# A change to a kernel

A Trainium2 kernel in raw Bass. Each change is traced through the code before it is run; then its result is given, and at the end why.

## The inputs

From the reference program:

~~~python
kernel_name = 'mk_adaln_d1_jaxref_r4_9f3fa3'
~~~

The reference program's inputs, by name, type and shape:

~~~text
L0_attn_x: float32 [1, 4096, 256]
L0_attn_mem: float32 [64, 256]
L0_attn_wq: float32 [256, 256]
L0_attn_wk: float32 [256, 256]
L0_attn_wv: float32 [256, 256]
L0_attn_wo: float32 [256, 256]
L0_attn_w1: float32 [1024, 256]
L0_attn_b1: float32 [1024]
L0_attn_w2: float32 [256, 1024]
L0_attn_b2: float32 [256]
L0_attn_lin1: float32 [256, 256]
L0_attn_lin2: float32 [256, 256]
L0_attn_alpha: float32 []
L0_attn_theta: float32 []
L0_ffn_wg: float32 [64, 256]
L0_ffn_shared_w1: float32 [1536, 256]
L0_ffn_shared_w2: float32 [256, 768]
L0_ffn_expert_w1: float32 [64, 1536, 256]
L0_ffn_expert_w2: float32 [64, 256, 768]
L0_c: float32 [1, 256]
L0_wmod: float32 [256, 1536]
~~~

## The kernel

This version passes the check below. Parts that the changes do not touch are left out, as marked.

~~~python
from contextlib import ExitStack
import concourse.bass as bass
from concourse import mybir
F32 = mybir.dt.float32
F32R = mybir.dt.float32r
BF16 = mybir.dt.bfloat16
I32 = mybir.dt.int32
U32 = mybir.dt.uint32
ALU = mybir.AluOpType
ACT = mybir.ActivationFunctionType
AX = mybir.AxisListType.X
P = 128
D = 256
DC = D // P
HID = 1024
HC = HID // P
HEADS = 4
DH = D // HEADS
MEM = 64
TOKENS = 4096
TILES = TOKENS // P
CH = 512
TPC = CH // P
CHUNKS = TOKENS // CH
E = 64
TOPK = 8
FFN = 768
FC = FFN // P
# ... lines 29 to 36 left out
def wait_past(engine, sem, value):
    if isinstance(value, int) and value <= 0:
        return
    engine.wait_ge(sem, value)
# ... lines 41 to 43 left out
def flat(a):
    names = "abcd"[:len(a.shape) - 1]
    return a.rearrange(f"p {' '.join(names)} -> p ({' '.join(names)})")
def mm_split(nc, out, w, x, first, last):
    pairs = ((w[0], x[0]), (w[0], x[1]), (w[1], x[0]))
    for i, (a, b) in enumerate(pairs):
        ins = nc.tensor.matmul(out, a, b, start=first and i == 0, stop=last and i == 2, skip_group_check=True)
    return ins
# ... lines 52 to 76 left out
def shared_buffers(nc, ctx, inner):
    def sb(where, name, shape, dt=F32):
        return where.enter_context(nc.sbuf_tensor(name, shape, dt))
# ... lines 80 to 85 stand in the diff
        "b2c": sb(inner, "b2c", [P, DC]),
    }
def cut(pair, *at):
    return tuple(t[at] for t in pair)
def memory_stage(nc, T, buf, psum, S):
    with ExitStack() as ctx:
        def sb(name, shape, dt=F32):
            return ctx.enter_context(nc.sbuf_tensor("a_" + name, shape, dt))
        def split(name, shape):
            return sb(name + "_high", shape, F32R), sb(name + "_low", shape, F32R)
        w1T, w2T, mod, ident, b1c, b2c = (buf[k] for k in ("w1T", "w2T", "mod", "ident", "b1c", "b2c"))
        wqk = sb("wqk", [P, 2, DC, D])
        wv = split("wv", [P, DC, D])
        woT = sb("woT", [P, DC, D])
        w2n = split("w2n", [P, DC, HID])
        b1row = sb("b1row", [P, HID])
# ... lines 102 to 104 left out
        keep = sb("keep", [P, 1])
        step = sb("step", [P, 1])
        cond = sb("cond", [P, DC])
# ... lines 108 to 114 stand in the diff
        dW1T = sb("dW1T", [P, DC, HID])
        dW2 = sb("dW2", [P, DC, HID])
# ... lines 117 to 123 stand in the diff
        half = sb("half", [P, TILES])
        x_in = [sb(f"x_in{p}", [P, D]) for p in range(2)]
        xn = sb("xn", [P, D])
        xm = sb("xm", [P, D])
# ... lines 128 to 135 stand in the diff
        npeak = sb("npeak", [P, HEADS])
        psums = sb("psums", [P, HEADS])
        prec = sb("prec", [P, HEADS])
        table = sb("table", [P, 1])
        prob = sb("prob", [P, HEADS, 2 * P])
        probT = sb("probT", [P, HEADS, 2, P])
# ... lines 142 to 149 stand in the diff
        hT = split("hT", [P, HC, P])
        pred = sb("pred", [P, D])
        e = sb("e", [P, D])
        es = split("e", [P, D])
        eT = split("eT", [P, DC, P])
        dz = sb("dz", [P, HID])
        dzs = split("dz", [P, HID])
        wmod = [t[:].rearrange("p a b -> p (a b)").rearrange("p (k n) -> p k n", k=DC) for t in (logit, prob)]
# ... lines 158 to 163 stand in the diff
            return psum[b][:, 0:n]
        def mm(out, lhsT, rhs, first, last):
            return nc.tensor.matmul(out, lhsT, rhs, start=first, stop=last, skip_group_check=True)
# ... lines 167 to 169 left out
        CLEARED = E // (TILES // 2)
        def known(n, least):
            return not isinstance(n, int) or n >= least
        x_rows = T["x"]
        x_chunks = T["x"].rearrange("(c t p) d -> c p t d", p=P, t=TPC)
        block = ctx.enter_context(nc.Block())
        @block.sync
        def _(sp):
            sp.dma_start(cond[:], T["c"]).then_inc(S("cond_in"), 16)
            sp.dma_start(x_in[0][P - MEM:P, :], T["mem"]).then_inc(S("mem_in"), 16)
            for j in range(3):
                sp.dma_start(wmod[j], T["wmod"][:, :, j * CH:(j + 1) * CH]).then_inc(S("wmod_in"), 16)
            sp.dma_start(wqk[:], T["wqkT"]).then_inc(S("wqk_in"), 16)
            sp.dma_start(wv_raw, T["wvT"]).then_inc(S("wv_in"), 16)
            sp.dma_start(dW1T[:], T["w1T"]).then_inc(S("w1_in"), 16)
# ... lines 185 to 191 left out
            for c in range(CHUNKS):
                wait_past(sp, S("stats"), c - PRE + 1)
                sp.dma_start(x_pre[c % PRE], x_chunks[c]).then_inc(S(f"x_pre{c}"), 16)
            sp.wait_ge(S("stats"), CHUNKS)
            for k in range(DC):
                sp.dma_start(again[k][:], T["w1T"][:, k, :]).then_inc(S("w1_again"), 16)
            for name, into in (("b2c", b2c), ("b1c", b1c), ("alpha", alpha), ("theta", theta)):
                sp.dma_start(into[:], T[name]).then_inc(S("small_in"), 16)
            def step(n, p):
                sp.wait_ge(S("xn"), n) if known(n, 1) else sp.wait_ge(S("xm"), 1)
                sp.dma_start(x_in[p][:], x_rows[bass.ds((n + 1) * P, P), :]).then_inc(S(f"x_in{p}"), 16)
                keep_xT(n)
                keep_swaT(n - 1)
            def keep_xT(n):
                if known(n, 1):
                    sp.wait_ge(S("xT"), n + 1)
                    sp.dma_start(T["xT"][bass.ds((n - 1) * P, P), :], flat(xT[:])).then_inc(S("xT_out"), 16)
            def keep_swaT(n):
                if known(n, 1):
                    sp.wait_ge(S("swaT"), n + 1)
                    sp.dma_start(T["swaT"][bass.ds((n - 1) * P, P), :], flat(swaT[:])).then_inc(S("swaT_out"), 16)
            def clear_slots(i):
                part = bass.ds(i * CLEARED, CLEARED)
                for half, rows in enumerate((P, CAP_B)):
                    sp.dma_start(slots[half * P:half * P + rows, part, :],
                                 fill[0:rows, half, :].unsqueeze(1).to_broadcast([rows, CLEARED, ROW]))\
# ... lines 218 to 222 left out
            for half, rows in enumerate((P, CAP_B)):
                sp.dma_start(T["out"][TOKENS + half * P:TOKENS + half * P + rows, :], fill[0:rows, half, 0:D])\
# ... lines 225 to 238 left out
            sp.wait_ge(S("swaT_out"), 16 * TILES)
        @block.gpsimd
        def _(pool):
# ... lines 242 to 253 stand in the diff
                prev = 1 - own
                a = masks[:, m, own * P:(own + 1) * P]
                pool.affine_select(out=a, in_=a, compare_op=ALU.is_ge, fill=NEG, base=0,
                                   pattern=[[-1, P]], channel_multiplier=1)
                b = masks[:, m, prev * P:(prev + 1) * P]
# ... lines 259 to 261 left out
            pool.memset(masks[:, 0, P:2 * P], NEG)
            pool.memset(masks[:, 0, 0:P - MEM], NEG)
            pool.memset(masks[:, 1, 0:P - MEM], NEG).then_inc(S("masks"), 1)
# ... lines 265 to 278 left out
            pool.tensor_tensor(flat(w2n[1][:]), flat(w2n_raw[:]), flat(w2n[0][:]).bitcast(F32), ALU.subtract)\
# ... lines 280 to 288 left out
            def body(n, more):
# ... lines 290 to 292 left out
                pool.wait_ge(S("sg"), n + 1)
                wait_past(pool, S("hT_mm"), 2 * n)
                wait_past(pool, S("h_low"), n)
                pool.tensor_tensor(h[:], zb[:], sg[:], ALU.mult).then_inc(S("h"), 1)
# ... lines 297 to 300 left out
                pool.tensor_tensor(gp[:], h[:], sg[:], ALU.mult).then_inc(S("h_sg"), 1)
                pool.wait_ge(S("h_sg"), n + 1)
                pool.tensor_tensor(sg[:], h[:], sg[:], ALU.add).then_inc(S("h_plus"), 1)
                pool.wait_ge(S("h_plus"), n + 1)
                pool.tensor_tensor(gp[:], sg[:], gp[:], ALU.subtract).then_inc(S("gp"), 1)
# ... lines 306 to 321 left out
        def _(act):
            act.wait_ge(S("cond_in"), 16)
            act.activation(cond_s[:], cond[:], ACT.Sigmoid).then_inc(S("cond_s"), 1)
            def weight_high(name, raw, high):
                act.wait_ge(S(name + "_in"), 16)
                act.copy(flat(high[:]), flat(raw)).then_inc(S("w_high"), 1)
            def turned(n):
                act.wait_ge(S("xT_mm"), n + 1)
                wait_past(act, S("qk_mm"), n)
                wait_past(act, S("xT_out"), (n - 1) * 16)
                act.copy(flat(xT[:]), bank(6, D)).then_inc(S("xT"), 1)
                wait_past(act, S("z_mm"), 2 * n)
                act.copy(flat(xTs[0][:]), bank(6, D)).then_inc(S("xT_high"), 1)
            def error_high(m):
                act.wait_ge(S("e"), m + 1)
                wait_past(act, S("dW_mm"), 8 * m)
                act.copy(es[0][:], e[:]).then_inc(S("e_high"), 1)
                act.wait_ge(S("eT_mm"), m + 1)
                wait_past(act, S("dh_mm"), 2 * m)
                act.copy(flat(eT[0][:]), bank(2, D)).then_inc(S("eT_high"), 1)
                wait_past(act, S("swaT_out"), (m - 1) * 16)
                act.copy(flat(swaT[:]), psum[2][:, D:2 * D]).then_inc(S("swaT"), 1)
            def dz_high(m):
                wait_past(act, S("dW_mm"), 8 * m)
                for g in range(2):
# ... lines 347 to 356 stand in the diff
                if not known(n, 1):
                    act.wait_ge(S("ones"), 1)
                act.activation(table[:], ones[:, 0:1], ACT.Exp)
# ... lines 360 to 365 left out
                act.wait_ge(S("zb"), 2 * n + 2)
                wait_past(act, S("gp"), n)
                act.activation(sg[:], zb[:], ACT.Sigmoid).then_inc(S("sg"), 1)
                if known(n, 1):
# ... lines 370 to 372 left out
                act.copy(xms[p][0][:], xm[:]).then_inc(S("xm_high"), 1)
                act.wait_ge(S("h"), n + 1)
                act.copy(hsp[p][0][:], h[:]).then_inc(S("h_high"), 1)
                act.wait_ge(S("probT_mm"), 2 * n + 2)
                wait_past(act, S("o_mm"), n)
                act.copy(flat(probT[:, 2:4, :, :]), bank(2)).then_inc(S("probT_hi"), 1)
                for g in range(2):
                    act.wait_ge(S("hT_mm"), 2 * n + g + 1)
                    wait_past(act, S("pred_mm"), n)
                    act.copy(flat(hT[0][:, 4 * g:4 * g + 4, :]), bank(3 + g)).then_inc(S("hT_high"), 1)
# ... lines 383 to 387 left out
                act.copy(swa[:], psum[7][:, D:2 * D]).then_inc(S("swa"), 1)
            weight_high("wv", wv_raw, wv[0])
            weight_high("w1", dW1T[:], w1T[0])
# ... lines 391 to 404 left out
            for i, grad in enumerate((dW2, dW1T)):
                act.wait_ge(S("dW"), 8 * LAST + 4 * (i + 1))
                act.activation(flat(grad[:]), flat(grad[:]), ACT.Copy, scale=step[:, 0:1]).then_inc(S("stepped"), 1)
            for g in range(4):
                if g == 2:
                    for k in range(DC):
                        act.wait_ge(S("w1_new"), k + 1)
                        act.copy(w1T[0][:, k, :], dW1T[:, k, :]).then_inc(S("w_high"), 1)
                act.wait_ge(S("w2T_mm"), g + 1)
                act.copy(flat(w2T[0][:, 2 * g:2 * g + 2, :]), bank(g)).then_inc(S("w_high"), 1)
        @block.vector
        def _(dve):
# ... lines 417 to 453 left out
            def deviations():
                dve.wait_ge(S("stats"), CHUNKS)
# ... lines 456 to 462 left out
            dve.wait_ge(S("masks"), 1)
            def normalise(n, p, loads):
# ... lines 465 to 467 left out
                dve.tensor_scalar(xn[:], x_in[p][:], moments[:, bass.ds(m, 1), 0], rstd[:, bass.ds(m, 1)],
                                  ALU.subtract, ALU.mult).then_inc(S("xn"), 1)
            def turned_low(n):
                dve.wait_ge(S("xT_high"), n + 1)
                wait_past(dve, S("z_mm"), 2 * n)
                dve.tensor_tensor(flat(xTs[1][:]), bank(6, D), flat(xTs[0][:]).bitcast(F32), ALU.subtract)\
                   .then_inc(S("xT_low"), 1)
            def error_low(m):
                dve.wait_ge(S("e_high"), m + 1)
                wait_past(dve, S("dW_mm"), 8 * m)
                dve.tensor_tensor(es[1][:], e[:], es[0][:].bitcast(F32), ALU.subtract).then_inc(S("e_low"), 1)
# ... lines 479 to 481 left out
                dve.tensor_tensor(flat(eT[1][:]), bank(2, D), flat(eT[0][:]).bitcast(F32), ALU.subtract)\
                   .then_inc(S("eT_low"), 1)
            def grad_z(m):
# ... lines 485 to 487 left out
                for g in range(2):
                    dve.wait_ge(S("dh_mm"), 2 * m + g + 1)
                    dve.tensor_tensor(dz[:, g * CH:(g + 1) * CH], bank((7, 0)[g]), gp[:, g * CH:(g + 1) * CH],
                                      ALU.mult).then_inc(S("dz"), 1)
                for g in range(2):
                    dve.wait_ge(S("dz_high"), 2 * m + g + 1)
                    c = slice(g * CH, (g + 1) * CH)
                    dve.tensor_tensor(dzs[1][:, c], dz[:, c], dzs[0][:, c].bitcast(F32), ALU.subtract)\
                       .then_inc(S("dz_low"), 1)
            def gather_dW(m, js):
                for j in js:
                    into = dW2 if j < 4 else dW1T
                    part = into[:, (j % 4) // 2, (j % 2) * CH:(j % 2 + 1) * CH]
                    dve.wait_ge(S("dW_mm"), 8 * m + j + 1)
# ... lines 502 to 514 stand in the diff
                    statistics(range(0, 2))
                for s in range(HEADS):
                    wait_past(dve, S("prob_exp"), n)
                    wait_apart(dve, S("s_mm"), 2 * n + s // 2 + 1, S("passed_dve"))
                    ins = dve.tensor_tensor_reduce(
                        out=logit[:, s, :], in0=psum[3 + s // 2][:, (s % 2) * D:(s % 2 + 1) * D], in1=masks[:, mask, :],
                        scale=float(DH) ** -0.5, scalar=-3e38, op0=ALU.add, op1=ALU.max, accum_out=peak[:, s:s + 1])
# ... lines 522 to 525 left out
                if not known(n, 1):
                    statistics(range(2, 4))
                for g in range(2):
                    dve.wait_ge(S("z_mm"), 2 * n + g + 1)
                    wait_past(dve, S("h"), n)
                    dve.tensor_tensor(zb[:, g * CH:(g + 1) * CH], bank(5 + g), b1row[:, g * CH:(g + 1) * CH], ALU.add)\
                       .then_inc(S("zb"), 1)
# ... lines 533 to 535 left out
                if not known(n, 1):
                    statistics(range(4, CHUNKS))
# ... lines 538 to 540 left out
                if known(n, 1):
                    if isinstance(n, int) and n == 1:
# ... lines 543 to 545 left out
                dve.tensor_tensor(xms[p][1][:], xm[:], xms[p][0][:].bitcast(F32), ALU.subtract)\
                   .then_inc(S("xm_low"), 1)
                if known(n, 1):
# ... lines 549 to 551 left out
                dve.tensor_copy(flat(probT[:, 0:2, :, :]), bank(1)).then_inc(S("probT_lo"), 1)
# ... lines 553 to 564 left out
                dve.tensor_copy(flat(oT[:]), bank(5, D)).then_inc(S("oT"), 1)
# ... lines 566 to 577 left out
                if not known(n, 1):
                    dve.tensor_tensor(e[:], pred[:], swa[:], ALU.subtract).then_inc(S("e_raw"), 1)
                    dve.wait_ge(S("e_raw"), 1)
                    dve.memset(e[0:P - MEM, :], 0.0).then_inc(S("e"), 1)
                else:
                    dve.tensor_tensor(e[:], pred[:], swa[:], ALU.subtract).then_inc(S("e"), 1)
# ... lines 584 to 609 left out
            dve.tensor_scalar(db[:], bank(4, HC + DC), step[:, 0:1], None, ALU.mult).then_inc(S("db"), 1)
# ... lines 611 to 615 left out
            for g in range(4):
# ... lines 617 to 623 left out
                dve.tensor_tensor(flat(w2T[1][:, 2 * g:2 * g + 2, :]), bank(g),
                                  flat(w2T[0][:, 2 * g:2 * g + 2, :]).bitcast(F32), ALU.subtract).then_inc(S("w_low"), 1)
            dve.wait_ge(S("b_new"), 1)
        @block.tensor
        def _(pe):
# ... lines 629 to 638 left out
            def turn_x(n):
                pe.wait_ge(S("xm"), n + 1)
                wait_past(pe, S("dW"), 8 * n - 10)
                if isinstance(n, int) and n == 1:
                    pe.wait_ge(S("zb"), 2)
# ... lines 644 to 654 left out
            def backward(m):
                pe.wait_ge(S("eT_low"), m + 1)
                if not known(m, 1):
                    pe.wait_ge(S("w2n_low"), 1)
                for g in range(2):
                    for k in range(DC):
                        ins = mm_split(nc, bank((7, 0)[g]), cut(eT, slice(None), k, slice(None)),
                                       cut(w2n, slice(None), k, slice(g * CH, (g + 1) * CH)), k == 0, k == DC - 1)
                    ins.then_inc(S("dh_mm"), 1)
            def gradient(m, p, tail=False):
# ... lines 665 to 667 left out
                for j in range(4):
# ... lines 669 to 672 left out
                    mm_split(nc, bank(DW_BANK[j]), cut(es, slice(None), slice((j // 2) * P, (j // 2 + 1) * P)),
                             cut(hsp[p], slice(None), slice((j % 2) * CH, (j % 2 + 1) * CH)), True, True)\
                        .then_inc(S("dW_mm"), 1)
                pe.wait_ge(S("xm_low"), m + 1)
                for j in range(4, 8):
                    if j < 6 and not tail:
                        pe.wait_ge(S("zb"), 2 * n + j - 3)
                    g = j - 4
                    pe.wait_ge(S("dz_low"), 2 * m + g % 2 + 1)
                    if j == 6:
                        pe.wait_ge(S("dz"), 2 * m + 2)
# ... lines 684 to 689 stand in the diff
                    pe.wait_ge(S("wqk_in"), 16)
                pe.wait_ge(S("xT"), n + 1)
                wait_past(pe, S("dW"), 8 * n - 8)
                for j in range(4):
                    for k in range(DC):
                        ins = mm(psum[0][:, j * P:(j + 1) * P], wqk[:, j // 2, k, (j % 2) * P:(j % 2 + 1) * P],
                                 xT[:, k, :], k == 0, k == DC - 1)
                ins.then_inc(S("qk_mm"), 1)
# ... lines 698 to 701 left out
                for k in range(DC):
                    ins = mm_split(nc, bank(1, D), cut(xTs, slice(None), k, slice(None)),
                                   cut(wv, slice(None), k, slice(None)), k == 0, k == DC - 1)
# ... lines 705 to 721 stand in the diff
                pe.wait_ge(S("prob"), n + 1)
                for g in range(2):
                    wait_past(pe, S("dW"), 8 * n - 7 + g)
# ... lines 725 to 742 left out
                for s in range(HEADS):
                    hd = HEAD_AT[s]
                    for t in range(2):
                        ins = mm(psum[5][(hd % 2) * DH:(hd % 2 + 1) * DH, (hd // 2) * P:(hd // 2 + 1) * P],
                                 v[:, t, hd * DH:(hd + 1) * DH], probT[:, s, t, :], t == 0, t == 1)
                ins.then_inc(S("o_mm"), 1)
                wait_past(pe, S("dW"), 8 * n - 1)
                for k in range(HC):
                    if k % 4 == 0:
                        pe.wait_ge(S("hT_low"), 2 * n + k // 4 + 1)
                    ins = mm_split(nc, bank(7, D), cut(hT, slice(None), k, slice(None)),
                                   cut(w2T, slice(None), k, slice(None)), k == 0, k == HC - 1)
# ... lines 755 to 776 left out
            for j in range(HC):
                mm(psum[4][:, j:j + 1], dz_sum[:, j * P:(j + 1) * P], ones[:, 0:1], True, True)
            for j in range(DC):
                ins = mm(psum[4][:, HC + j:HC + j + 1], e_sum[:, j * P:(j + 1) * P], ones[:, 0:1], True, True)
# ... lines 781 to 787 left out
def token_stage(nc, T, buf, psum, S):
    with ExitStack() as ctx:
        def sb(name, shape, dt=F32):
            return ctx.enter_context(nc.sbuf_tensor("b_" + name, shape, dt))
        def split(name, shape):
            return sb(name + "_high", shape, F32R), sb(name + "_low", shape, F32R)
        w1T, w2T, mod, ident, b1c, b2c = (buf[k] for k in ("w1T", "w2T", "mod", "ident", "b1c", "b2c"))
        linT = sb("linT", [P, 2, DC, D])
        wgT = sb("wgT", [P, DC, E])
        s1T = split("s1T", [P, DC, 2 * FFN])
        s2T = split("s2T", [P, FC, D])
        before = sb("before", [P, P], BF16)
        every = sb("every", [P, P], BF16)
        slot_base = sb("slot_base", [P, E])
        token = sb("token", [P, TPC], I32)
        carry = sb("carry", [P, E])
# ... lines 804 to 810 stand in the diff
        g2 = sb("g2", [P, TPC, D])
        x = sb("x", [P, TPC, D])
        x2 = sb("x2", [P, TPC, D])
# ... lines 814 to 818 left out
        hT = sb("hT", [P, DC, CH])
        hTs = split("hT", [P, DC, CH])
# ... lines 821 to 840 left out
        def bank(b, n=CH):
            return psum[b][:, 0:n]
        def mm(out, lhsT, rhs, first, last):
            return nc.tensor.matmul(out, lhsT, rhs, start=first, stop=last, skip_group_check=True)
# ... lines 845 to 854 left out
        base = g2
# ... lines 856 to 862 left out
        block = ctx.enter_context(nc.Block())
        @block.sync
        def _(sp):
            def tiles(c):
                return bass.ds(c * TPC, TPC)
# ... lines 868 to 891 left out
            with sp.Fori(1, CHUNKS - 2) as c:
                load_xT(c + 2)
                load_swaT(c + 1)
                store(c)
                load(c + 1)
            load_swaT(CHUNKS - 1)
# ... lines 898 to 905 stand in the diff
            pool.memset(every[:], 1.0)
            pool.memset(carry[:], 0.0).then_inc(S("set"), 1)
            pool.wait_ge(S("set"), 1)
# ... lines 909 to 913 left out
            def scatter(c):
                pool.wait_ge(S("index"), c)
                for t in range(TPC):
# ... lines 917 to 920 left out
                    for k in range(TOPK):
                        pool.indirect_dma_start(
                            out=T["slots"], out_offset=bass.IndirectOffsetOnAxis(ap=index[:, t, k:k + 1], axis=0),
                            in_=row[:, t % 2, k, :], in_offset=None,
                            bounds_check=last_slot, oob_is_err=False).then_inc(S(f"row_out{t % 2}"), 16)
                pool.tensor_scalar(token[:], token[:], float(CH), None, ALU.add).then_inc(S("token"), 1)
# ... lines 927 to 929 left out
            with pool.Fori(2, CHUNKS + 1) as c:
                scatter(c)
            pool.wait_ge(S("row_out0"), CHUNKS * TPC // 2 * TOPK * 16)
            pool.wait_ge(S("row_out1"), CHUNKS * TPC // 2 * TOPK * 16)
        @block.scalar
        def _(act):
            def late(c):
                for g in range(2):
                    act.wait_ge(S("hT_mm"), 2 * c - 1 + g)
                    act.copy(hT[:, :, g * D:(g + 1) * D],
                             bank(g).rearrange("p (k t) -> p k t", k=DC)).then_inc(S("hT"), 1)
                act.wait_ge(S("hT"), 2 * c)
                act.copy(flat(hTs[0][:]), flat(hT[:])).then_inc(S("hT_high"), 1)
                act.wait_ge(S("lg"), c)
                act.activation(gate[:], lg[:], ACT.Exp).then_inc(S("gate_exp"), 1)
            def late_row(c, t):
# ... lines 946 to 948 left out
                act.copy(row[:, t % 2, :, D:D + 1], w8[:, t, :].unsqueeze(2)).then_inc(S("row_part"), 1)
            def late_shared(c):
                def high(j):
                    act.wait_ge(S("gT"), (c - 1) * FC + j + 1)
                    act.copy(gTs[0][:, j, :], gT[:, j, :]).then_inc(S("gT_high"), 1)
                for j in range(FC):
                    act.wait_ge(S("sh_mm"), (c - 1) * 2 * FC + 2 * j + 1)
                    wait_past(act, S("gT"), (c - 1) * FC + max(j - 1, 0))
# ... lines 957 to 964 left out
            def x_high(c):
                act.wait_ge(S("xT_in"), 16 * (c + 1))
                wait_past(act, S("z_mm"), c * HC)
                act.copy(xTs[0][:], xT[:]).then_inc(S("xT_high"), 1)
            def body(c, after, more):
                for j in range(HC + 1):
                    if j < HC:
                        act.wait_ge(S("z_mm"), c * HC + j + 1)
# ... lines 973 to 975 left out
                    if j > 0:
                        act.wait_ge(S("h2"), c * HC + j)
                        wait_past(act, S("om_mm"), 2 * c)
                        act.copy(h2[0][:, j - 1, :], hidden[:, j - 1, :]).then_inc(S("h2_high"), 1)
                if after:
                    late(c)
                if not after:
                    act.wait_ge(S("s1_in"), 16)
                    act.copy(flat(s1T[0][:]), s1_raw).then_inc(S("s1_high"), 1)
                if more:
                    x_high(c + 1)
                for g, (dst, banks) in enumerate(((g1, (5, 6)), (g2, (7, 0)))):
                    for m in range(DC):
                        act.wait_ge(S("lin_mm"), c * 4 + 2 * g + m + 1)
# ... lines 990 to 999 left out
            act.copy(flat(s2T[0][:]), s2_raw).then_inc(S("s2_high"), 1)
# ... lines 1001 to 1008 left out
        def _(dve):
# ... lines 1010 to 1012 left out
            def x_low(c):
                dve.wait_ge(S("xT_high"), c + 1)
                low(xTs[1][:], xT[:], xTs[0][:]).then_inc(S("xT_low"), 1)
            def h2_low(c):
                for g in range(4):
                    dve.wait_ge(S("h2_high"), c * HC + 2 * g + 2)
                    part = slice(2 * g, 2 * g + 2)
                    low(flat(h2[1][:, part, :]), flat(hidden[:, part, :]), flat(h2[0][:, part, :]))\
                        .then_inc(S("h2_low"), 1)
            def route(c):
# ... lines 1023 to 1026 left out
                dve.tensor_tensor(lg[:], lp, wide(lmax[:], E), ALU.subtract).then_inc(S("lg"), 1)
                dve.wait_ge(S("hT_high"), c)
                low(flat(hTs[1][:]), flat(hT[:]), flat(hTs[0][:])).then_inc(S("hT_low"), 1)
# ... lines 1030 to 1088 left out
            def merge(c):
# ... lines 1090 to 1092 left out
                dve.tensor_tensor(g2[:], g2[:], om[:], ALU.mult).then_inc(S("parts"), 1)
                dve.wait_ge(S("parts"), c + 1)
                dve.tensor_tensor(g1[:], g1[:], g2[:], ALU.add).then_inc(S("merged"), 1)
            def gT_low(c, j):
                dve.wait_ge(S("gT_high"), (c - 1) * FC + j + 1)
                low(gTs[1][:, j, :], gT[:, j, :], gTs[0][:, j, :]).then_inc(S("gT_low"), 1)
            def shared(c):
                for j in range(FC):
                    if j < TPC:
                        weights_of(c, j)
                    dve.wait_ge(S("sil"), (c - 1) * FC + j + 1)
                    dve.wait_ge(S("sh_mm"), (c - 1) * 2 * FC + 2 * j + 2)
# ... lines 1105 to 1152 left out
            def body(c, after, more):
# ... lines 1154 to 1156 left out
                for m in range(DC):
                    dve.wait_ge(S("om_mm"), 2 * c + m + 1)
                    wait_past(dve, S("parts"), c)
                    dve.tensor_scalar(block_of(om, m), by_tile(bank(3 + m)), b2c[:, m:m + 1], None, ALU.add)\
                       .then_inc(S("om"), 1)
# ... lines 1162 to 1164 left out
                else:
                    dve.wait_ge(S("s1_high"), 1)
                    low(flat(s1T[1][:]), s1_raw, flat(s1T[0][:])).then_inc(S("s1_low"), 1)
                merge(c)
                if not after:
                    dve.wait_ge(S("s2_high"), 1)
                    low(flat(s2T[1][:]), s2_raw, flat(s2T[0][:])).then_inc(S("s2_low"), 1)
# ... lines 1172 to 1187 left out
        def _(pe):
# ... lines 1189 to 1204 left out
            def ranks(c):
                pe.wait_ge(S("chosen"), c)
                flat = chosen_b[:].rearrange("p t e -> p (t e)")
                mm(psum[1][:, 0:TPC * E], every[:], flat, True, True)
                mm(psum[1][:, D:D + TPC * E], before[:], flat, True, True).then_inc(S("rank_mm"), 1)
            def shared(c, tail):
                for i in range(2 * FC):
                    j, part = i // 2, i % 2
# ... lines 1213 to 1215 left out
                    if not tail:
                        if i == 1:
                            pe.wait_ge(S("om"), 2 * c + 2)
# ... lines 1219 to 1222 left out
                    if i >= 8:
                        pe.wait_ge(S("gT"), (c - 1) * FC + (i - 8) // 2 + 1)
# ... lines 1225 to 1229 left out
                for g in range(2):
                    for t in range(2):
                        for k in range(FC):
                            if g == 0 and t == 0:
                                pe.wait_ge(S("gT_low"), (c - 1) * FC + max(k, 2) + 1)
# ... lines 1235 to 1238 left out
            def gate_of_attention(c, m):
                for k in range(DC):
                    ins = mm(bank(5 + m), linT[:, 0, k, m * P:(m + 1) * P], block_of(swaT, k), k == 0, k == DC - 1)
                ins.then_inc(S("lin_mm"), 1)
            def body(c, after):
                pe.wait_ge(S("xT_low"), c + 1)
                for j in range(HC):
# ... lines 1246 to 1249 left out
                    for k in range(DC):
                        ins = mm_split(nc, bank(BANK_Z[j]), cut(w1T, slice(None), k, slice(j * P, (j + 1) * P)),
                                       [block_of(a, k) for a in xTs], k == 0, k == DC - 1)
                    ins.then_inc(S("z_mm"), 1)
# ... lines 1254 to 1256 left out
                pe.wait_ge(S("h2"), c * HC + 6)
# ... lines 1258 to 1260 left out
                pe.wait_ge(S("h2"), c * HC + 7)
# ... lines 1262 to 1264 left out
                pe.wait_ge(S("h2"), c * HC + 5)
                for m in range(DC):
                    for k in range(HC):
                        if m == 0 and k % 2 == 0:
                            pe.wait_ge(S("h2_low"), c * 4 + k // 2 + 1)
                        ins = mm_split(nc, bank(3 + m), cut(w2T, slice(None), k, slice(m * P, (m + 1) * P)),
                                       cut(h2, slice(None), k, slice(None)), k == 0, k == HC - 1)
# ... lines 1272 to 1282 stand in the diff
                for g in range(2):
                    for b in range(4):
                        t, k = 2 * g + b // 2, b % 2
# ... lines 1286 to 1292 left out
            with pe.Fori(2, CHUNKS) as c:
                body(c, True)
            turn_rows(CHUNKS)
            gates(CHUNKS)
            ranks(CHUNKS)
            shared(CHUNKS, True)
def expert_stage(nc, T, buf, psum, S):
    with ExitStack() as ctx:
# ... lines 1301 to 1307 stand in the diff
        xT = [sb(f"xT{p}", [P, DC, CAP]) for p in range(2)]
        sil = sb("sil", [P, FC, CAP])
        gT = [sb(f"gT{p}", [P, FC, CAP]) for p in range(2)]
# ... lines 1311 to 1313 left out
        H = FC // 2
        Y_BANK = (5, 7)
        def mm(out, lhsT, rhs, first, last):
            return nc.tensor.matmul(out, lhsT, rhs, start=first, stop=last, skip_group_check=True)
# ... lines 1318 to 1323 left out
        block = ctx.enter_context(nc.Block())
        @block.sync
        def _(sp):
            def load_w2(n, p):
                wait_past(sp, S("y_mm"), n - 1)
                sp.dma_start(w2[p][:], T["e2T"][bass.ds(n, 1)].rearrange("a p k f -> p (a k) f"))\
                  .then_inc(S(f"w2_in{p}"), 16)
            def step(n, q, rows_in, weights_in):
                p = q % 2
# ... lines 1333 to 1341 stand in the diff
            load_w2(E - 1, 1)
        @block.scalar
        def _(act):
            def y_cols(n):
                for m in range(DC):
                    act.wait_ge(S("y_mm"), n + 1)
                    wait_past(act, S("yR_mm"), n)
                    ins = act.copy(yT[:, m, :], psum[Y_BANK[m]][:, 0:CAP])
                ins.then_inc(S("yT"), 1)
            def step(n, q, rows_in, weights_in):
                p = q % 2
                act.wait_ge(S("xT_mm"), n + 1)
                wait_past(act, S("h_mm"), (n - 1) * 4)
                act.copy(flat(xT[p][:]), psum[0][:, 0:DC * CAP]).then_inc(S("xT"), 1)
                if not isinstance(n, int) or n >= 1:
                    y_cols(n - 1)
                for g in range(2):
                    act.wait_ge(S("h_mm"), 4 * n + 2 * g + 1)
                    wait_past(act, S("gT"), 2 * n - 1 + g)
                    act.activation(flat(sil[:, g * H:(g + 1) * H, :]), psum[1 + 2 * g][:, 0:H * CAP], ACT.Silu)\
# ... lines 1362 to 1365 left out
        def _(dve):
# ... lines 1367 to 1373 left out
            def step(n, q, rows_in, weights_in):
                p = q % 2
                for g in range(2):
                    dve.wait_ge(S("sil"), 2 * n + g + 1)
                    dve.wait_ge(S("h_mm"), 4 * n + 2 * g + 2)
                    wait_past(dve, S("y_mm"), n - 1)
                    dve.tensor_tensor(flat(gT[p][:, g * H:(g + 1) * H, :]), psum[2 + 2 * g][:, 0:H * CAP],
                                      flat(sil[:, g * H:(g + 1) * H, :]), ALU.mult).then_inc(S("gT"), 1)
                if not isinstance(n, int) or n >= 1:
# ... lines 1383 to 1386 left out
        def _(pool):
            last_row = pool.to_reg(TOKENS + CAP - 1)
            def step(n, q, rows_in, weights_in):
                wait_past(pool, S("added"), n * 32)
                wait_apart(pool, S("y"), n + 1, S("passed_pool"))
                for y, x in ((ya, xa[q]), (yb, xb[q])):
                    pool.indirect_dma_start(
                        out=T["out"], out_offset=bass.IndirectOffsetOnAxis(ap=x[:, D + 1:D + 2].bitcast(U32), axis=0),
# ... lines 1395 to 1399 left out
        def _(pe):
            def turn_x(n, q, rows_in):
                pe.wait_ge(S(f"x_in{q}"), rows_in * 32)
                wait_past(pe, S("xT"), n)
                for k in range(DC):
                    nc.tensor.transpose(psum[0][:, k * CAP:k * CAP + P], xa[q][:, k * P:(k + 1) * P], ident[:])
                    ins = nc.tensor.transpose(psum[0][:, k * CAP + P:(k + 1) * CAP], xb[q][:, k * P:(k + 1) * P],
# ... lines 1407 to 1413 stand in the diff
                        wait_past(pe, S("sil" if part == 0 else "gT"), 2 * n - 1 + g)
                        for j in range(H):
                            col = ((FC if part == 0 else 0) + g * H + j) * P
                            for k in range(DC):
                                ins = mm(psum[1 + 2 * g + part][:, j * CAP:(j + 1) * CAP], w1[p][:, k, col:col + P],
                                         xT[p][:, k, :], k == 0, k == DC - 1)
                        ins.then_inc(S("h_mm"), 1)
            def down(n, p, weights_in):
                pe.wait_ge(S(f"w2_in{p}"), weights_in * 16)
                wait_past(pe, S("yT"), n)
                for g in range(2):
                    pe.wait_ge(S("gT"), 2 * n + g + 1)
                    for m in range(DC):
                        for k in range(g * H, (g + 1) * H):
                            ins = mm(psum[Y_BANK[m]][:, 0:CAP], w2[p][:, k, m * P:(m + 1) * P], gT[p][:, k, :],
                                     k == 0, k == FC - 1)
# ... lines 1430 to 1437 left out
            def step(n, q, rows_in, weights_in):
                p = q % 2
                late = not isinstance(n, int) or n >= 1
                turn_x(n, q, rows_in)
                if late:
                    down(n - 1, 1 - p, weights_in - (1 - p))
                up(n, p, weights_in)
# ... lines 1445 to 1449 left out
def build(nc, T):
    def run(stage, prefix, buf):
        sems = Sems(nc, prefix)
        stage(nc, T, buf, psum, sems)
        sems.clear()
    with ExitStack() as ctx:
        psum = [ctx.enter_context(nc.psum_tensor(f"bank{b}", [P, CH], F32)) for b in range(8)]
        with ExitStack() as inner:
            buf = shared_buffers(nc, ctx, inner)
# ... lines 1459 to 1461 left out
def kernel(**inputs):
# ... lines 1463 to 1466 left out
    def split(w):
        k, n = w.shape
        return np.ascontiguousarray(w.reshape(k // P, P, n).transpose(1, 0, 2))
# ... lines 1470 to 1496 left out
    T = {k: nc.dram_tensor("in_" + k, v.shape, mybir.dt.from_np(v.dtype), kind="ExternalInput").ap()
         for k, v in arrays.items()}
# ... lines 1499 to 1505 left out
~~~

## The check

Each version is built for the chip and then run in the instruction-level simulator with its race detector on. The run must end, and the outputs must be finite and agree with the reference within bounds. A version can fail by a data race, a semaphore race, a deadlock, NaN or inf, wrong values, a read of memory that it has not written, or a refusal by the build. The simulator fills memory that was never written with NaN and refuses most reads of bytes that still belong to an earlier tile. The race detector takes semaphore waits and drains, with what follows from them, as order. Queue order serves between TensorE's matmuls and transposes, except in the row-tile case below; on another engine it does not order a compute instruction's write after an earlier compute instruction's read, whatever the distance. It also counts as data races, when nothing orders them, two engines on one PSUM bank and 32-partition quadrant, reads included; two matmuls from different row tiles of one tiling mode into one bank and quadrant; and two Pool instructions in which different Q7 cores both read or both write the same 16 partitions, the cores being counted from each operand's start partition. A wait on an engine's compute instruction covers its earlier compute instructions. Most reads of SBUF or PSUM bytes last written under another tensor's name are refused, padding included.

## Change 1, to the kernel above

~~~diff
--- before.py
+++ after.py
@@ -80,6 +80,7 @@
     return {
         "mod": sb(ctx, "mod", [P, 6, D]),
         "ident": sb(ctx, "ident", [P, P]),
+        "early": sb(ctx, "early", [P, HC * CH]),
         "w1T": [sb(inner, f"w1T_{part}", [P, DC, HID], F32R) for part in ("high", "low")],
         "w2T": [sb(inner, f"w2T_{part}", [P, HC, D], F32R) for part in ("high", "low")],
         "b1c": sb(inner, "b1c", [P, HC]),
@@ -108,7 +109,6 @@
         cond_s = sb("cond_s", [P, DC])
         cond_w = sb("cond_w", [P, DC, P])
         ones = sb("ones", [P, P])
-        clamp = sb("clamp", [P, 2, D])
         masks = sb("masks", [P, 4, 2 * P])
         fill = sb("fill", [P, 2, ROW])
         slot_id = sb("slot_id", [P, 2], I32)
@@ -117,7 +117,7 @@
         dz_sum = sb("dz_sum", [P, HID])
         e_sum = sb("e_sum", [P, D])
         db = sb("db", [P, HC + DC])
-        again = [sb(f"again{p}", [P, HID]) for p in range(2)]
+        again = [buf["early"][:, p * HID:(p + 1) * HID] for p in range(2)]
         stats = sb("stats", [P, TILES, 6])
         moments = sb("moments", [P, TILES, 2])
         rstd = sb("rstd", [P, TILES])
@@ -128,8 +128,8 @@
         xms = [split(f"xm{p}", [P, D]) for p in range(2)]
         xT = sb("xT", [P, DC, P])
         xTs = split("xT", [P, DC, P])
-        qT = sb("qT", [P, DC, P])
-        kT = sb("kT", [P, DC, 2, P])
+        qT = split("qT", [P, DC, P])
+        kT = split("kT", [P, DC, 2, P])
         v = sb("v", [P, 2, D])
         logit = sb("logit", [P, HEADS, 2 * P])
         peak = sb("peak", [P, HEADS])
@@ -142,8 +142,7 @@
         oT = sb("oT", [P, DC, P])
         swa = sb("swa", [P, D])
         swaT = sb("swaT", [P, DC, P])
-        zb = sb("zb", [P, HID])
-        sg = sb("sg", [P, HID])
+        zb, sg = (buf["early"][:, p * HID:(p + 1) * HID] for p in (2, 3))
         h = sb("h", [P, HID])
         hsp = [split(f"h{p}", [P, HID]) for p in range(2)]
         gp = sb("gp", [P, HID])
@@ -158,6 +157,7 @@
         wmod.append(probT[:].rearrange("p a b c -> p (a b c)").rearrange("p (k n) -> p k n", k=DC))
         w2n_raw = sb("w2n_raw", [P, DC, HID])
         wv_raw = h[:, 0:DC * D].rearrange("p (k n) -> p k n", k=DC)
+        clamp = h[:, 2 * D:4 * D].rearrange("p (k n) -> p k n", k=2)
         x_pre = [a[:].rearrange("p (t d) -> p t d", t=TPC) for a in (again[0], again[1], dz, gp, dz_sum)]
         PRE = len(x_pre)
         def bank(b, n=CH):
@@ -242,12 +242,15 @@
             pool.memset(ident[:], 0.0)
             pool.memset(ones[:], 1.0).then_inc(S("ones"), 1)
             pool.memset(x_in[0][0:P - MEM, :], 0.0)
-            pool.memset(kT[:, :, 1, :], 0.0)
-            pool.memset(v[:, 1, :], 0.0).then_inc(S("kv_zero"), 1)
+            pool.memset(v[:, 1, :], 0.0)
             pool.memset(e_sum[:], 0.0)
             pool.memset(fill[:], 0.0)
             pool.memset(masks[:], 0.0).then_inc(S("zeroed"), 1)
             pool.wait_ge(S("zeroed"), 1)
+            for part in kT:
+                ins = pool.tensor_copy(part[:, :, 1, :], masks[:, 0, :].rearrange("p (c t) -> p c t", c=DC))
+            ins.then_inc(S("kv_zero"), 1)
+            pool.wait_ge(S("kv_zero"), 1)
             pool.affine_select(out=ident[:], in_=ident[:], compare_op=ALU.not_equal, fill=1.0, base=0,
                                pattern=[[-1, P]], channel_multiplier=1).then_inc(S("ident"), 1)
             for m, own in ((0, 0), (1, 1), (2, 0), (3, 1)):
@@ -347,10 +350,15 @@
                     act.wait_ge(S("dz"), 2 * m + g + 1)
                     act.copy(dzs[0][:, g * CH:(g + 1) * CH], dz[:, g * CH:(g + 1) * CH]).then_inc(S("dz_high"), 1)
             def body(n, p, more):
+                act.wait_ge(S("qk_mm"), n + 1)
+                wait_past(act, S("s_mm"), 2 * n)
+                if not known(n, 1):
+                    act.wait_ge(S("kv_zero"), 1)
+                act.copy(flat(qT[0][:]), bank(0, D))
+                act.copy(kT[0][:, :, p, :], psum[0][:, D:2 * D].rearrange("p (c t) -> p c t", c=DC))\
+                   .then_inc(S("qk_high"), 1)
                 act.wait_ge(S("v_mm"), n + 1)
                 wait_past(act, S("o_mm"), n)
-                if not known(n, 1):
-                    act.wait_ge(S("kv_zero"), 1)
                 act.copy(v[:, p, :], bank(1, D)).then_inc(S("v"), 1)
                 if known(n, 1):
                     error_high(n - 1)
@@ -502,13 +510,10 @@
                     wait_past(dve, S("dW"), 8 * m + j - 7)
                     dve.tensor_tensor(part, part, bank(DW_BANK[j]), ALU.add).then_inc(S("dW"), 1)
             def body(n, p, mask, loads):
-                dve.wait_ge(S("qk_mm"), n + 1)
-                wait_past(dve, S("s_mm"), 2 * n)
-                dve.tensor_copy(flat(qT[:]), bank(0, D))
-                if not known(n, 1):
-                    dve.wait_ge(S("kv_zero"), 1)
-                dve.tensor_copy(kT[:, :, p, :], psum[0][:, D:2 * D].rearrange("p (c t) -> p c t", c=DC))\
-                   .then_inc(S("qk"), 1)
+                dve.wait_ge(S("qk_high"), n + 1)
+                dve.tensor_tensor(flat(qT[1][:]), bank(0, D), flat(qT[0][:]).bitcast(F32), ALU.subtract)
+                dve.tensor_tensor(kT[1][:, :, p, :], psum[0][:, D:2 * D].rearrange("p (c t) -> p c t", c=DC),
+                                  kT[0][:, :, p, :].bitcast(F32), ALU.subtract).then_inc(S("qk"), 1)
                 if known(n, 1):
                     error_low(n - 1)
                 else:
@@ -684,6 +689,11 @@
                     mm_split(nc, bank(DW_BANK[j]), cut(xms[p], slice(None), slice((g // 2) * P, (g // 2 + 1) * P)),
                              cut(dzs, slice(None), slice((g % 2) * CH, (g % 2 + 1) * CH)), True, True)\
                         .then_inc(S("dW_mm"), 1)
+            def hidden_layer(n, g):
+                for k in range(DC):
+                    ins = mm_split(nc, bank(5 + g), cut(xTs, slice(None), k, slice(None)),
+                                   cut(w1T, slice(None), k, slice(g * CH, (g + 1) * CH)), k == 0, k == DC - 1)
+                ins.then_inc(S("z_mm"), 1)
             def body(n, p, more):
                 first = not known(n, 1)
                 if first:
@@ -705,17 +715,15 @@
                 ins.then_inc(S("v_mm"), 1)
                 if not first:
                     turn_error(n - 1)
+                hidden_layer(n, 0)
                 pe.wait_ge(S("qk"), n + 1)
                 for b in range(2):
+                    rows = slice(b * DH, (b + 1) * DH)
                     for c in range(DC):
-                        ins = mm(psum[3 + b][:, c * D:(c + 1) * D], qT[b * DH:(b + 1) * DH, c, :],
-                                 kT[b * DH:(b + 1) * DH, c, :, :], True, True)
+                        ins = mm_split(nc, psum[3 + b][:, c * D:(c + 1) * D], cut(qT, rows, c, slice(None)),
+                                       cut(kT, rows, c, slice(None), slice(None)), True, True)
                     ins.then_inc(S("s_mm"), 1)
-                for g in range(2):
-                    for k in range(DC):
-                        ins = mm_split(nc, bank(5 + g), cut(xTs, slice(None), k, slice(None)),
-                                       cut(w1T, slice(None), k, slice(g * CH, (g + 1) * CH)), k == 0, k == DC - 1)
-                    ins.then_inc(S("z_mm"), 1)
+                hidden_layer(n, 1)
                 if not first:
                     backward(n - 1)
                     gradient(n - 1, 1 - p)
@@ -804,7 +812,7 @@
         xT = sb("xT", [P, TPC, D])
         xTs = split("xT", [P, TPC, D])
         swaT = sb("swaT", [P, TPC, D])
-        hidden = sb("hidden", [P, HC, CH])
+        hidden = buf["early"][:].rearrange("p (j n) -> p j n", j=HC)
         h2 = split("h2", [P, HC, CH])
         om = sb("om", [P, TPC, D])
         g1 = sb("g1", [P, TPC, D])
@@ -898,8 +906,12 @@
             store(CHUNKS - 2)
             load(CHUNKS - 1)
             store(CHUNKS - 1)
+            sp.wait_ge(S("gT_low"), CHUNKS * FC)
+            sp.dma_start(buf["early"][:, 0:DC * 2 * FFN], T["e1T"][0].rearrange("p k f -> p (k f)"))\
+              .then_inc(S("w1_first"), 16)
             store(CHUNKS)
             sp.wait_ge(S("base_out"), 16 * CHUNKS)
+            sp.wait_ge(S("w1_first"), 16)
         @block.gpsimd
         def _(pool):
             pool.memset(before[:], 1.0)
@@ -1272,11 +1284,12 @@
                     ins.then_inc(S("om_mm"), 1)
                 if after:
                     ranks(c)
-                pe.wait_ge(S("om"), 2 * c + 2)
-                for m in range(DC):
-                    for k in range(DC):
+                for k in range(DC):
+                    pe.wait_ge(S("om"), 2 * c + k + 1)
+                    for m in range(DC):
                         ins = mm(bank((7, 0)[m]), linT[:, 1, k, m * P:(m + 1) * P], block_of(om, k), k == 0, k == DC - 1)
-                    ins.then_inc(S("lin_mm"), 1)
+                        if k == DC - 1:
+                            ins.then_inc(S("lin_mm"), 1)
                 if after:
                     shared(c, False)
                 pe.wait_ge(S("merged"), c + 1)
@@ -1301,7 +1314,7 @@
         def sb(name, shape, dt=F32):
             return ctx.enter_context(nc.sbuf_tensor("c_" + name, shape, dt))
         mod, ident = buf["mod"], buf["ident"]
-        w1 = [sb(f"w1_{p}", [P, DC, 2 * FFN]) for p in range(2)]
+        w1 = [buf["early"][:, 0:DC * 2 * FFN].rearrange("p (k f) -> p k f", k=DC), sb("w1_1", [P, DC, 2 * FFN])]
         w2 = [sb(f"w2_{p}", [P, FC, D]) for p in range(2)]
         xa = [sb(f"xa{q}", [P, ROW]) for q in range(4)]
         xb = [sb(f"xb{q}", [CAP_B, ROW]) for q in range(4)]
@@ -1333,9 +1346,10 @@
                 wait_past(sp, S("added"), (n - 3) * 32)
                 sp.dma_start(xa[q][:], T["slots"][bass.ds(n * CAP, P), :]).then_inc(S(f"x_in{q}"), 16)
                 sp.dma_start(xb[q][:], T["slots"][bass.ds(n * CAP + P, CAP_B), :]).then_inc(S(f"x_in{q}"), 16)
-                wait_past(sp, S("h_mm"), (n - 1) * 4)
-                sp.dma_start(w1[p][:], T["e1T"][bass.ds(n, 1)].rearrange("a p k f -> p (a k) f"))\
-                  .then_inc(S(f"w1_in{p}"), 16)
+                if not isinstance(n, int) or n >= 1:
+                    wait_past(sp, S("h_mm"), (n - 1) * 4)
+                    sp.dma_start(w1[p][:], T["e1T"][bass.ds(n, 1)].rearrange("a p k f -> p (a k) f"))\
+                      .then_inc(S(f"w1_in{p}"), 16)
                 if not isinstance(n, int) or n >= 1:
                     load_w2(n - 1, 1 - p)
             experts(sp, step)
@@ -1407,7 +1421,7 @@
                                               ident[0:CAP_B, 0:CAP_B])
                 ins.then_inc(S("xT_mm"), 1)
             def up(n, p, weights_in):
-                pe.wait_ge(S(f"w1_in{p}"), weights_in * 16)
+                wait_past(pe, S(f"w1_in{p}"), (weights_in - (1 - p)) * 16)
                 pe.wait_ge(S("xT"), n + 1)
                 for g in range(2):
                     for part in range(2):
~~~

### Trace

**Step 1. The hunks.**
- shared_buffers: new `early` [P, 4096] F32, allocated in `ctx`, so it lives across all three stages.
- memory_stage buffers: `clamp` becomes the view `h[:, 512:1024]`. `again` is `early` columns 0..2047, `zb` is 2048..3071 and `sg` is 3072..4095. `qT` and `kT` become F32R high/low pairs.
- Pool: `kv_zero` moves onto two copies of zeroed `masks` into `kT` slot 1.
- ACT body: writes `qT[0]` and `kT[0]`, new semaphore `qk_high`. DVE body: writes the low parts, increments `qk`.
- PE body: `hidden_layer(n, 0)` before the `qk` wait; scores use `mm_split`; `hidden_layer(n, 1)` after.
- token_stage: `hidden` is a view of `early`. SP prefetches expert 0's w1 with `w1_first`. The `om` linear loop becomes k-outer.
- expert_stage: `w1[0]` is a view of `early`, no w1 load at n = 0, and the `w1_in` counts shift.

**Step 2. Space in the memory stage.** Per partition in 4-byte words: shared 1536+128+4096+4096+4096+8+2 = 13962. The printed private tensors up to `slot_id` (wqk 1024, wv 1024, woT 512, w2n 4096, b1row 1024, keep to slot_id about 1932 with ROW near 258) give about 9612. dW1T and dW2 add 4096; dz_sum, e_sum and db 1290; stats to half 320; x_in, xn and xm 1024; xms 1024; xT and xTs 768; qT and kT 1536; v 512; logit, prob and probT 3072; peak to table 17; oT, swa and swaT 768; h 1024; hsp 4096; gp 1024; hT 2048; pred, e, es and eT 1536; dz and dzs 3072; w2n_raw 2048. The private sum is about 38887 and the total about 52849 words, or 211396 bytes. The Trainium skill's SBUF page puts usable space near 208 KiB, 212992 bytes. Three tensor lines (102 to 104) are left out, and ROW and padding are not printed. The change itself adds 3 KiB (qT, kT) and removes 2 KiB (clamp), so the net is +1 KiB. About 1.5 KiB is left for the hidden lines. This fits if they hold one 1 KiB row and small scalars; the total cannot be closed exactly.

**Step 3. Are the aliases safe in names and time?** `again`, `zb` and `sg` occupy disjoint columns of `early`. `x_pre` uses [P, 4, 256] views of 1024 columns, as before. `wv_raw` covers `h` columns 0..511 and `clamp` 512..1023, so the two do not overlap. The first compute write of `h` waits for `sg` 1, hence for `zb`, hence for DVE inside body(0). Clamp's reader is in left-out lines, so whether it comes earlier is not shown; nothing printed reads it later.

**Step 4. The zeroing.** `masks` is zeroed, and `pool.wait_ge(S("zeroed"), 1)` orders the copies. The source `masks[:, 0, :]` has 256 columns, split 2 x 128, matching `part[:, :, 1, :]`. Both parts are written as F32R by a real instruction. `kv_zero` reaches 1 after the second copy and covers the first copy and the `v` memset. Pool waits for it before `affine_select` touches `masks`, so the write after the read is ordered. All operands start at partition 0, so each core stays on its own partitions.

**Step 5. The high/low pairs, n = 0, 1, middle.** At n = 0 ACT waits for `qk_mm` 1 and `kv_zero` 1, writes both highs and sets `qk_high` to 1. DVE waits for 1, reads bank 0 with one PSUM input and one SBUF input, and sets `qk` to 1. ACT and DVE are therefore ordered on bank 0. At n = 1 ACT also waits for `s_mm` 2, so PE has finished reading tile 0's `qT`; DVE inherits this through `qk_high`. PE's read of slot 1 at n = 0 follows `qk`, which carries `kv_zero`. ACT's `v` write lost its own `kv_zero` wait, but the same queue already passed that value. A middle n uses the same numbers shifted, with slot p replaced only after the previous scores ended.

Does PE overwrite bank 0 before those reads? For n of 1 and more its next writer is `backward(n - 1)` with g = 1, after the `qk` wait.

**Step 6. Can ACT's new first wait deadlock?** ACT used to wait for `v_mm` n+1, which PE issues after `qk_mm` n+1. The new wait is weaker, and `s_mm` 2n belongs to the preceding body. DVE now needs ACT to enter body n. ACT's printed end of body n-1 needs only the swa product of n-1, which needs `oT` from DVE body n-1. No cycle appears.

**Step 7. The earlier `hidden_layer(n, 0)`.** It writes bank 5. The preceding contents are the `o_mm` of n-1, read by DVE's `oT` copy. PE needs `oT` for the swa product of n-1, and its visible order puts later work behind that. Before `gradient` writes with j = 4, PE waits for `zb` 2n+1. The `xTs` operands are also used by the v product just before. The wait for `w1T`'s low part at n = 0 may stand in lines 698 to 701; these are left out. If DVE makes it before `turned_low(0)`, the `xT_low` completion covers it. No printed line shows a fault.

**Step 8. The split scores.** For each c, three matmuls accumulate into 256 columns with `start` only on the first. The second c clears the bank's bits, but c = 0 is already complete, and bits are cleared without data. Rows 0..63 go to bank 3 and rows 64..127 to bank 4, so row tiles never share a bank. The pairs are q0k0, q0k1 and q1k0, the right approximation. F32R at 64 rows is the one new operand form; the Trainium skill does not forbid it.

**Step 9. The om linear.** k = 0 waits for `om` 2c+1, which is block 0 and DVE's earlier work; k = 1 waits for 2c+2. The groups m = 0 and 1 live in banks 7 and 0, so interleaving clears nothing of the other. `lin_mm` rises twice at k = 1, in the order m = 0, 1, as ACT expects. The one DVE read no longer awaited first is bank 4, untouched here.

**Step 10. The prefetch.** It writes columns 0..3071 of `early`. `gT_low` 48 is DVE's last one of chunk 8, after its `h2_low` reads of `hidden` for chunk 7. The last `gT_low` waited for `gT_high`, so ACT's reads have ended as well. SP has issued every load by then, and only `store(CHUNKS)` follows, which `gT_low` does not need. SP waits for `w1_first` 16 before the block closes.

**Step 11. Expert counts.** With weights_in = n//2 + 1: n = 0 waits for 0, which is skipped; n = 1 waits for `w1_in1` 16; n = 2 waits for `w1_in0` 16, its first load; n = 63 waits for `w1_in1` 512, the 32nd load. The load for n = 2 waits for `h_mm` 4, so expert 0's reads have ended. Expert 0's bytes were written under the name `early` and are read under it. Stage C grows by 4 KiB and is far from full by its printed tensors.

**Step 12. Weighing.** No printed line yields a fault. The riskiest new access is the prefetch over `hidden`, closed by `sp.wait_ge(S("gT_low"), CHUNKS * FC)`. What remains is the tight space sum of stage A, clamp's unseen reader and the unseen `w1T` wait. The forecast is that the version passes.

Verdict before the run: it passes the check (chance of passing: 77 in 100).

### Result

The version passed the check.

## Why change 1 passed

A near version failed with a data race:

~~~text
RaceCondition: Single-core race (core 0)
WRITE(a_masks) without proper synchronization with prior op READ(a_masks) which is Pool instruction #13, but this WRITE is only synchronized with Pool instructions through #11.
Prior Instruction I-199 :  PL TensorCopy out=[dt.float32r@a_kT_low_set+128:[[512, 128], [256, 2], [1, 128]]] in=[dt.float32@a_masks_set:[[1024, 128], [1, 256]]]  update:S[a_kv_zero]++1
Current Instruction I-203 :  PL TensorScalarAffineSelect out=[dt.float32@a_masks_set:[[1024, 128], [1, 128]]] in=[R[Pool_val_-246811958_204], dt.float32@a_masks_set:[[1024, 128], [1, 128]]] base=0 pattern=[[-1, 128]] channel_multiplier=1 compare_op=AluOpType.is_ge fill_value=nan 
~~~

From that version to this one:

~~~diff
--- before.py
+++ after.py
@@ -251,4 +251,5 @@
                 ins = pool.tensor_copy(part[:, :, 1, :], masks[:, 0, :].rearrange("p (c t) -> p c t", c=DC))
             ins.then_inc(S("kv_zero"), 1)
+            pool.wait_ge(S("kv_zero"), 1)
             pool.affine_select(out=ident[:], in_=ident[:], compare_op=ALU.not_equal, fill=1.0, base=0,
                                pattern=[[-1, P]], channel_multiplier=1).then_inc(S("ident"), 1)
~~~

The easiest place to break is Pool's start-up. The change zeroes slot 1 of `kT` with copies that read `masks[:, 0, :]`, and the same queue then rewrites `masks` with `affine_select`. The deciding rule comes from the check: on an engine other than TensorE, queue order does not order a compute instruction's write after an earlier compute instruction's read. The line that keeps it right is `pool.wait_ge(S("kv_zero"), 1)`, placed directly after the copies. `kv_zero` rises on the low copy, and a wait on a compute instruction covers its engine's earlier compute instructions, so the high copy is ordered too.

The near version differs only by lacking that line. Its message pairs I-199, the copy into `a_kT_low` reading `a_masks` and incrementing `a_kv_zero`, with I-203, the select writing `a_masks`. The read is Pool instruction #13, and the write is synchronized only through #11, likely the `masks` memset that `zeroed` covers. The increment existed; Pool did not wait on it.

Both instructions start at partition 0, so each Q7 core reads and rewrites its own 16 partitions. The skill's GPSIMD page names only a hazard between different cores, so harm on a chip from the near version is unlikely (not run).

The trace in hindsight. The forecast was right. Step 4 decided it: it names the copies' read of `masks`, the wait on `kv_zero` and the `affine_select` behind it, which is the pair in the near version's message. Step 2's total recounts to 52849 words, 211396 bytes, leaving about 1,400 bytes below about 212,800. Steps 2, 3 and 7 rest on left-out lines: the hidden tensors and `ROW`, clamp's reader, and the waits for `oT` and for `w1T`'s low part. The pass settles these doubts for the build and the simulator, as it does step 8's F32R operands of 64 rows. Step 12 ranks the prefetch over `hidden` as riskiest; its closing line holds, but the near version broke at step 4's place.

To carry over. When a Pool memset is replaced by a copy from a buffer that Pool rewrites soon after, check that Pool itself waits on the copy's semaphore, or on what follows from it, or has an explicit drain, before the rewrite; an increment meant for other engines orders nothing on Pool's own queue for this checker while no wait leads back to Pool.
